# A change to a kernel

A Trainium2 kernel in raw Bass. Each change is traced through the code before it is run; then its result is given, and at the end why.

## The inputs

From the reference program:

~~~python
kernel_name = 'mk_conv_seq_d2_conv_nchw256_r4_4a30dc'
~~~

The reference program's inputs, by name, type and shape:

~~~text
x: float32 [8, 64, 32, 32]
L0_conv_ln1_scale: float32 [64]
L0_conv_ln1_bias: float32 [64]
L0_conv_w_qkv: float32 [64, 192]
L0_conv_b_qkv: float32 [192]
L0_conv_w_proj: float32 [64, 64]
L0_conv_b_proj: float32 [64]
L0_conv_rel_bias_table: float32 [225, 8]
L0_conv_ln2_scale: float32 [64]
L0_conv_ln2_bias: float32 [64]
L0_conv_w_mlp1: float32 [64, 256]
L0_conv_b_mlp1: float32 [256]
L0_conv_w_mlp2: float32 [256, 64]
L0_conv_b_mlp2: float32 [64]
L1_conv_pw1_w: float32 [64, 64]
L1_conv_pw1_b: float32 [64]
L1_conv_fc1_w: float32 [128, 64]
L1_conv_fc1_b: float32 [128]
L1_conv_fc2_w: float32 [64, 128]
L1_conv_fc2_b: float32 [64]
L1_conv_off_w: float32 [6, 64]
L1_conv_off_b: float32 [6]
L1_conv_dw3: float32 [64, 1, 3, 3]
L1_conv_dw5: float32 [64, 1, 5, 5]
L1_conv_dw7: float32 [64, 1, 7, 7]
L1_conv_pw_w: float32 [64, 192]
L1_conv_pw_b: float32 [64]
~~~

## The kernel

This version passes the check below. Parts that the changes do not touch are left out, as marked.

~~~python
import numpy as np
import concourse.bass as bass
from concourse import mybir
from contextlib import ExitStack
B, C, H, W = 8, 64, 32, 32
WS, NH, HD = 8, 8, 8
NB4 = B // 2
PIX = H * W
COLS = NB4 * PIX
G = 512
NG = COLS // G
NW = G // (WS * WS)
T = WS * WS
# ... lines 14 to 25 left out
GATES = ((0, 1), (1, 1), (2, NB4 - 2))
# ... lines 27 to 58 left out
_WEIGHTS = {"vec": 16, "proj_w": 128, "mlp2_w": 2 * C, "pw1_w": 128, "fc1_w": 2 * C, "fc2_w": C, "off_w": 6,
            "off_bias": 6, "fc2_bias": C, "fuse_w": 3 * C, "taps": 3 * NTAP}
_RAW = {"qkv": 3 * 128, "proj": 128, "mlp1": HIDDEN}
# ... lines 62 to 72 left out
def conv_seq_kernel(nc, d, out):
    F32, F32R = mybir.dt.float32, mybir.dt.float32r
    ALU, ACT, AX = mybir.AluOpType, mybir.ActivationFunctionType, mybir.AxisListType
    ctx = ExitStack()
    with ctx:
# ... lines 78 to 88 left out
        x1 = x2 = x
# ... lines 90 to 93 left out
        vec = weight("vec")
        proj_w = weight("proj_w")
        mlp2_w = weight("mlp2_w").rearrange("p (f c) -> p f c", f=2)
        pw1_w, fc1_w, fc2_w, off_w = (weight(n) for n in ("pw1_w", "fc1_w", "fc2_w", "off_w"))
# ... lines 98 to 107 left out
        square_logvar = sb("square_logvar", [128, 2, G])
        square, logvar = square_logvar[:, 0, :], square_logvar[:, 1, :]
        square_logvar2 = sb("square_logvar2", [128, 2, G])
# ... lines 111 to 114 left out
        h_sum = sb("h_sum", [128, NG])
# ... lines 116 to 119 left out
        q_heads = at("q_heads", [128, 2, NH, G], F32R)
        k_blocks = at("k_blocks", [128, 2, 2, 2, NW // 2, 2 * T], F32R)
        k_heads = at("k_heads", [128, NH, G], F32R)
# ... lines 123 to 127 left out
        k_parts = at("k_parts", [128, 2, 2, 2, G // 2], F32R)
        q_parts = at("q_parts", [128, 2, 2, G], F32R)
        normed, rstd = (at(n, [128, G]) for n in ("normed", "rstd"))
        attended, rstd2 = (at(n, [128, G]) for n in ("attended", "rstd2"))
        projected = square2
        inv_sum = at("inv_sum", [128, 2 * 4 * T // 32, 2])
        parts = at("parts", [128, 2, G], F32R)
# ... lines 135 to 146 left out
        before_v = 2 * NH * G + 8 * G + NH * G + 4 * G + NW * 128 + NH * T + NW * NH * T
        small = sb("small", [128, before_v - 2 * NB4 * PIMG - 4 * SIMG - 2 * NKT * 128])
        hidden = sb("hidden", [128, 2, 4, G])
# ... lines 150 to 155 left out
        conv_w1 = sb("conv_w1", [128, 2, NKT, 128], F32R)
# ... lines 157 to 170 left out
        psum = ctx.enter_context(nc.psum_tensor("psum", [128, 8, 512], F32))
        NORM, MISC0, MISC1, MAX0, PROB0, PV = 0, 1, 2, 3, 5, 7
        VAR2_LAST = 2
        S = {n: sem(n) for n in (
# ... lines 175 to 179 left out
            "dv_normed", "dv_k_low", "dv_q_low", "k_heads_in", "q_blocked", "q_blocks_in", "k_blocks_in0", "k_blocks_in1", "q_heads_in0", "q_heads_in1", "dv_max", "dv_maxt", "dv_minus", "dv_turned", "dv_inv", "dv_ratios", "dv_att", "dv_x1", "dv_normed2",
            "pe_mlp1", "pe_mlp2", "pe_pw1", "ac_gelu", "ac_relu", "dv_x2", "dv_hsum",
# ... lines 182 to 184 left out
        HIDDEN0, MLP, PW1, GATE, CONV0 = 3, 1, (7, 2), 0, 3
        def x_view(g, s):
            base = g * G + s * (G // 2)
            return x[:, bass.ds(base, G // 2)].rearrange("p (a w b) -> p w a b", a=WS, b=WS)
        def stripe(t, s):
            return t[:, s * (G // 2):(s + 1) * (G // 2)].rearrange("p (w a b) -> p w a b", a=WS, b=WS)
        def image_rows(part, n, b4, half):
            img = images[:, part, bass.ds(b4, 1), :].rearrange("p b (y x) -> p (b y) x", x=PW)
            return img[:, PAD + half * 16:PAD + half * 16 + 16, PAD:PAD + W]
        def taps_window(w, m):
            o = (TAP - KERNELS[m]) // 2
            return w.rearrange("p (h x) o -> p h x o", x=TAP)[:, :, o:TAP - o, :]
        def factors(b4, bh, m):
            o = (TAP - KERNELS[m]) // 2
            shape = [128, NKT // TAP, KERNELS[m], C]
            tap = tap_w[:, m, bass.ds(2 * b4 + bh, 1), :]
            tap = tap.rearrange("p b (h x) -> p (b h) x", x=TAP)[:, :, o:TAP - o]
            return tap.unsqueeze(3).to_broadcast(shape), fuse_w[:, m, :].unsqueeze(1).unsqueeze(1).to_broadcast(shape)
        def odd_row_weights(copy, bh, part, shifts):
            w = conv_w[bh][:, part].bitcast(F32)
            for shift in shifts:
                if shift > 0:
                    ins = copy(conv_w[bh][shift * KS:(shift + 1) * KS, part, :, C:], w[(shift - 1) * KS:shift * KS, :, 0:C])
                else:
# ... lines 209 to 214 stand in the diff
        def low_part(engine, whole, high, low):
            return engine.tensor_tensor(low, whole, high.bitcast(F32), ALU.subtract)
        def low_of_x(engine, n):
            for s in range(2):
                ins = low_part(engine, x_view(n, s), stripe(parts[:, 0, :], s), stripe(parts[:, 1, :], s))
            ins.then_inc(S["x_low"], 1)
        def low_of_x1(engine, c):
            engine.wait_ge(S["ac_x1"], c + 1)
            low_part(engine, x1[:, bass.ds(c * G, G)], parts[:, 0, :], parts[:, 1, :]).then_inc(S["x1_low"], 1)
        def low_of_square2(engine, c):
            engine.wait_ge(S["ac_sq2"], c + 1)
            low_part(engine, square2, parts[:, 0, :], parts[:, 1, :]).then_inc(S["square2_low"], 1)
        def low_of_square(engine):
            low_part(engine, square, parts[:, 0, :], parts[:, 1, :]).then_inc(S["square_low"], 1)
        def halves(t):
            return t.rearrange("p (s c) -> p s c", s=2)
# ... lines 231 to 233 left out
        def of_half(t, half):
            return t[:, half * (NH // 2):(half + 1) * (NH // 2), :]
        def not_in_half(half):
            a = _AT["not_in_half"][0] + half
# ... lines 238 to 240 left out
        def bias_rows(rel, half, windows):
            rel = of_half(rel.bitcast(F32).rearrange("p (h t) -> p h t", h=NH), half)
            return rel.unsqueeze(2).to_broadcast([128, NH // 2, len(windows), T])
        def key_rows(half):
            return of_half(k_heads, half).rearrange("p h (w t) -> p h w t", t=T)
        def query_rows(part, half, windows):
            rows = of_half(q_heads[:, part], half).rearrange("p h (w t) -> p h w t", t=T)
# ... lines 248 to 251 left out
        def _(sp):
# ... lines 253 to 256 left out
            load_x(0, slice(0, G), S["x_first"])
# ... lines 258 to 260 left out
            def load_bias(n, name):
                src = bass.AP(d[name].tensor, d[name].offset, [[side * NH, WS], [NH, WS], [1, run]])
                for half in range(2):
                    rows = rel_raw[half * T:(half + 1) * T, n, :, :]
                    sp.dma_start(rows.rearrange("p f h -> p (f h)")[:, 0:run], src).then_inc(S[f"rel_in{n}"], 16)
            load_bias(0, "rel_flipped")
            load_x(0, slice(G, PIX), S["x_in0"])
# ... lines 268 to 283 left out
            def spread_queries(n, half):
                if n == 0:
                    sp.wait_ge(S[f"q_heads_set{half}"], 1 + half)
                else:
                    sp.wait_ge(S["pe_scores"], NW * (n - 1) + (half + 1) * NW // 2)
                sp.wait_ge(S["dv_q_low"], n + 1)
                some = slice(half * G // 2, (half + 1) * G // 2)
                for h in range(NH):
                    sp.dma_start(of_head(q_heads, h)[:, :, h, some].bitcast(F32), of_head(q_parts, h)[:, n % 2, :, some].bitcast(F32)
                                 ).then_inc(S[f"q_heads_in{half}"], 16)
# ... lines 294 to 304 left out
            def copy_images(b4, bh):
                sp.wait_ge(S["po_images"], NBORDER + 2 * b4 + 2)
                for r in range(SHIFTS):
                    src = images[bh * C:bh * C + KS, :, bass.ds(b4, 1), r * PW:r * PW + SIMG].rearrange("p l b f -> p (l b) f")
                    sp.dma_start(shifted[r * KS:(r + 1) * KS, bh, :, :].bitcast(F32), src.bitcast(F32)).then_inc(S[f"shift_in{bh}"], 16)
            def store(b4, bh):
                sp.wait_ge(S["dv_result"], 2 * b4 + bh + 1)
                sp.dma_start(out[bass.ds(bh * NB4 + b4, 1), :, :].rearrange("b c f -> (b c) f"),
                             x2[bh * C:(bh + 1) * C, bass.ds(b4 * PIX, PIX)]).then_inc(S["out_done"], 16)
# ... lines 314 to 324 left out
        def _(pool):
# ... lines 326 to 344 left out
            def key_blocks(n, par, s):
                pool.wait_ge(S["pe_scores"], NW * (n - 1) + (s + 1) * NW // 2)
                pool.wait_ge(S["dv_k_low"], n + 1)
                for hh, bh, r in QUADRANTS:
                    pool.dma_start(k_blocks[r, hh, s, :, :, bh * T:(bh + 1) * T].bitcast(F32).rearrange("p l w t -> p (l w) t"),
                                   k_parts[r, par, s].bitcast(F32).rearrange("p l (w t) -> p (l w) t", t=T)).then_inc(S[f"k_blocks_in{s}"], 16)
            def query_blocks(n, par):
                pool.wait_ge(S["ac_q_high"], n + 1)
                pool.wait_ge(S["pe_max"], NW * n)
                for hh, bh, r in QUADRANTS:
                    pool.dma_start(q_blocks[r, hh, :, bh * T:(bh + 1) * T].bitcast(F32),
                                   q_parts[r, par, 0, :].bitcast(F32).rearrange("p (w t) -> p w t", t=T)).then_inc(S["q_blocks_in"], 16)
            def step(g, nxt, far, after, prev, par):
                if far is not None:
                    low_of_next_square(far)
                if nxt is not None:
                    key_blocks(nxt, 1 - par, 0)
# ... lines 362 to 364 left out
                if nxt is not None:
                    key_blocks(nxt, 1 - par, 1)
                if after is not None:
                    low_of_next_x(after)
                if far is not None:
                    query_blocks(far, par)
# ... lines 371 to 383 left out
            step(NG - 1, None, None, None, NG - 2, 1)
            pool.wait_ge(S["pe_scores"], NW * NG)
            every = images[:].rearrange("p l b f -> p (l b) f").bitcast(F32)
            edge = PAD * PW + PAD
            pool.memset(every[:, :, 0:edge], 0.0).then_inc(S["po_images"], 1)
            pool.memset(every[:, :, edge + W:edge + W + (H - 1) * PW].rearrange("p i (y x) -> p i y x", x=PW)[:, :, :, 0:2 * PAD], 0.0
                        ).then_inc(S["po_images"], 1)
            pool.memset(every[:, :, PIMG - edge:], 0.0).then_inc(S["po_images"], 1)
            pool.wait_ge(S["pe_pv"], 2 * NG)
            pool.memset(ones, 1.0).then_inc(S["zeroed"], 1)
            def low_image(n, b4, half):
                pool.wait_ge(S["ac_relu"], n + 1)
                pool.tensor_tensor(image_rows(1, n, b4, half), relu_out[:, half, :].rearrange("p (y x) -> p y x", x=W),
                                   image_rows(0, n, b4, half).bitcast(F32), ALU.subtract).then_inc(S["po_images"], 1)
            def no_row(bh):
                pool.memset(conv_w[bh][0:KS, :, 0:TAP, C:].bitcast(F32), 0.0).then_inc(S["po_no_row"], 1)
# ... lines 400 to 407 stand in the diff
            act.dma_start(consts[:, 0:NFIRST], d["consts"][:, 0:NFIRST]).then_inc(S["center_in"], 16)
            act.dma_start(vec, d["weights"][:, 0:_WAT["vec"][1]]).then_inc(S["qkv_in"], 16)
            nqkv = _RAT["qkv"][1]
            act.dma_start(raw[:, 0:nqkv], d["raw"][:, 0:nqkv]).then_inc(S["qkv_in"], 16)
            def load_tables(which):
                act.add_instruction(mybir.InstLoadActFuncSet(name=nc.get_next_instruction_name(),
                                                             engine=mybir.EngineType.Activation, act_func_set_id=which))
            LN_AND_EXP, GELU = 6, 10
            load_tables(LN_AND_EXP)
            act.wait_ge(S["center_in"], 16)
            act.activation(v_blocks[:].rearrange("p a (b c) -> p (a b) c", c=32),
                           const("sum_columns").unsqueeze(1).to_broadcast([128, 2 * NW * NH, 32]), ACT.Copy).then_inc(S["v_set"], 1)
            def high_of_x(n):
                for s in range(2):
                    ins = act.copy(stripe(parts[:, 0, :], s), x_view(n, s))
                ins.then_inc(S["x_high"], 1)
# ... lines 424 to 432 left out
            def evacuate_k(n, par):
# ... lines 434 to 439 left out
                act.activation(k_parts[:, par, :, 0, :], halves(psum[:, MISC1, :]), ACT.Identity, bias=qkv_bias[:, 1:2]).then_inc(S["ac_k_high"], 1)
            def evacuate_q(n, par):
# ... lines 442 to 447 left out
                act.activation(q_parts[:, par, 0, :], psum[:, MISC0, :], ACT.Identity, bias=q_bias[:, 0:1]).then_inc(S["ac_q_high"], 1)
# ... lines 449 to 454 left out
            def evacuate_v(n, par):
                act.wait_ge(S["pe_v"], n + 1)
                vb = v_blocks[:, par, :].rearrange("p (w two h e) -> p w two h e", two=2, h=NH, e=32)
# ... lines 458 to 468 left out
            def high_of_x1(c):
                act.wait_ge(S["dv_x1"], c + 1)
                act.copy(parts[:, 0, :], x1[:, bass.ds(c * G, G)]).then_inc(S["ac_x1"], 1)
# ... lines 472 to 475 left out
            def inverse_deviation2(c):
# ... lines 477 to 479 left out
                if not (isinstance(c, int) and c == 0):
                    act.wait_ge(S["dv_normed2"], 2 * c)
                act.activation(rstd2[:], logvar2, ACT.Exp, scale=-0.5).then_inc(S["ac_rstd2"], 1)
            def step(g, nxt, far, after, prev, par):
                exponentials(g, 0)
                if nxt is not None:
                    evacuate_v(nxt, 1 - par)
# ... lines 487 to 505 left out
                if far is not None:
                    evacuate_k(far, par)
# ... lines 508 to 511 left out
                if far is not None:
                    evacuate_q(far, par)
            square_of_centered(0)
            act.wait_ge(S["eps_set"], 1)
            act.dma_start(weights[:, _WAT["vec"][1]:], d["weights"][:, _WAT["vec"][1]:]).then_inc(S["weights_in"], 16)
            inverse_deviation(0)
            act.wait_ge(S["consts_in"], 16)
            for half in range(2):
                ins = act.activation(k_blocks[:, half, :, 0], reversal().rearrange("p (s w) t -> p s w t", s=2), ACT.Copy, scale=not_in_half(half))
# ... lines 521 to 530 left out
            def late_bias(part, rel):
                late = range(NW // 2, NW)
                for half in range(2):
                    ins = act.activation(query_rows(part, half, late), bias_rows(rel, half, late), ACT.Copy, scale=not_in_half(half))
# ... lines 535 to 544 left out
            step(0, 1, 2, 3, None, 0)
            act.wait_ge(S["x_in2"], 32)
            step(1, 2, 3, 4, 0, 1)
            act.wait_ge(S["x_in3"], 32)
            with act.Fori(1, NG // 2 - 2) as i:
                step(2 * i, 2 * i + 1, 2 * i + 2, 2 * i + 3, 2 * i - 1, 0)
                step(2 * i + 1, 2 * i + 2, 2 * i + 3, 2 * i + 4, 2 * i, 1)
            step(NG - 4, NG - 3, NG - 2, NG - 1, NG - 5, 0)
            step(NG - 3, NG - 2, NG - 1, None, NG - 4, 1)
            step(NG - 2, NG - 1, None, None, NG - 3, 0)
            step(NG - 1, None, None, None, NG - 2, 1)
            def gelu(n, par, blocks=range(4)):
                for m in blocks:
                    act.wait_ge(S["pe_mlp1"], 4 * n + m + 1)
                    act.activation(hidden[:, par, m, :], psum[:, HIDDEN0 + m, :], ACT.Gelu,
                                   bias=mlp1_bias[:, m % 2:m % 2 + 1]).then_inc(S["ac_gelu"], 1)
# ... lines 561 to 567 stand in the diff
            def gate(k):
                mem, n = gates[k], 2 * GATES[k][1]
                act.wait_ge(S["gate_dve"], k * GATE_STEPS + 5)
                act.activation(mem["score_tanh"][0:n], mem["score_row"][0:n], ACT.Tanh, scale=0.5).then_inc(S["gate_act"], 1)
                act.wait_ge(S["gate_dve"], k * GATE_STEPS + 6)
                act.activation(mem["offset"], mem["offset"], ACT.Tanh).then_inc(S["gate_act"], 1)
                act.wait_ge(S["gate_act"], k * GATE_ACT + 2)
                act.activation(mem["gain"], mem["offset"], ACT.Tanh, scale=0.5).then_inc(S["gate_act"], 1)
                act.activation(mem["shift"], mem["offset"], ACT.Tanh).then_inc(S["gate_act"], 1)
            def even_high(u, bh):
                act.wait_ge(S["dv_whole"], u + 1)
                if not (isinstance(u, int) and u < 2):
                    act.wait_ge(S["pe_conv"], u - 1)
                act.copy(conv_w[bh][:, 0, :, 0:C], whole_w[:, bh]).then_inc(S["ac_high"], 1)
                act.wait_ge(S["ac_high"], u + 1)
            def high_weights(u, bh):
                even_high(u, bh)
                odd_row_weights(act.copy, bh, 0, range(SHIFTS)).then_inc(S["ac_odd_high"], 1)
                act.wait_ge(S["low_weights"], u + 1)
                odd_row_weights(act.copy, bh, 1, range(2)).then_inc(S["ac_odd"], 1)
            gelu(0, 0)
            act.wait_ge(S["pe_pv"], 2 * NG)
            gelu(1, 1, range(0, 2))
            evacuate_projection(NG - 1)
            gelu(1, 1, range(2, 4))
            high_of_x1(NG - 1)
            gelu(2, 0, range(0, 2))
# ... lines 595 to 605 stand in the diff
            gelu(5, 1)
            relu(3, 1, 1)
            gelu(6, 0)
            relu(4, 2, 0)
            even_high(0, 0)
            odd_row_weights(act.copy, 0, 0, range(1, 2))
            gelu(7, 1)
            relu(5, 2, 1)
            odd_row_weights(act.copy, 0, 0, (0, 2, 3)).then_inc(S["ac_odd_high"], 1)
            relu(6, 3, 0)
            gate(1)
            even_high(1, 1)
            odd_row_weights(act.copy, 1, 0, range(SHIFTS)).then_inc(S["ac_odd_high"], 1)
            relu(7, 3, 1)
            act.wait_ge(S["low_weights"], 2)
            odd_row_weights(act.copy, 1, 1, range(2)).then_inc(S["ac_odd"], 1)
# ... lines 622 to 628 left out
        def _(pe):
            def over_channels(bank, which):
                for part in range(2):
                    ins = pe.matmul(psum[:, bank, :], center_average[:, which, :], parts[:, part, :], start=part == 0, stop=part == 1)
# ... lines 633 to 659 left out
            def scores_for_max(n, w):
# ... lines 661 to 666 left out
                elif w == 1:
                    pe.wait_ge(S["ac_v"], 4 * (n + 1))
                elif w == 2:
# ... lines 670 to 674 left out
                for hh in range(2):
                    ins = pe.matmul(max_bank(w)[:, hh * G // 2:(hh + 1) * G // 2], q_blocks[:, hh, w, :],
# ... lines 677 to 681 left out
            def scores(g, w):
# ... lines 683 to 692 left out
                bank = psum[:, PROB0 + w % 2, :]
                pe.matmul(bank, pick[:, w, :], minus_max[:, :, :], start=True, stop=False)
                for hh in range(2):
                    for k_part, q_part in ((0, 0), (0, 1), (1, 0)):
                        ins = pe.matmul(bank[:, hh * G // 2:(hh + 1) * G // 2], k_blocks[:, hh, w // (NW // 2), k_part, w % (NW // 2), :],
                                        of_half(q_heads[:, q_part], hh)[:, :, w * T:(w + 1) * T], start=False, stop=hh + k_part == 2)
                ins.then_inc(S["pe_scores"], 1)
            def weighted_values(g, quad, par):
# ... lines 701 to 704 left out
                for p in range(4):
                    for hh in range(2):
                        for j in range(4):
# ... lines 708 to 710 left out
                            ins = pe.matmul(psum[32 * j:32 * j + 32, PV, column:column + T], v_blocks[:, par, at:at + 32],
# ... lines 712 to 724 left out
            def variance2(c):
                pe.wait_ge(S["square2_low"], c + 1)
                bank = MISC0
                if isinstance(c, int) and c == NG - 1:
                    pe.wait_ge(S["ac_proj"], NG)
                    bank = VAR2_LAST
                elif isinstance(c, int) and c + 3 >= NG:
# ... lines 732 to 735 left out
                over_channels(bank, 1).then_inc(S["pe_var2"], 1)
            def step(g, nxt, far, prev, par):
# ... lines 738 to 754 left out
                weighted_values(g, 0, par)
# ... lines 756 to 769 left out
                weighted_values(g, 1, par)
# ... lines 771 to 775 left out
            for m in range(3):
                ins = pe.matmul(psum[:, PV, m:m + 1], qkv_raw[:, m, :], vec[:, 1:2], start=True, stop=True)
# ... lines 778 to 784 left out
            for f in range(2):
                pe.matmul(psum[:, PV, 3 + f:4 + f], mlp1_raw[0:C, f * 128:(f + 1) * 128], vec[0:C, 3:4], start=True, stop=True)
# ... lines 787 to 801 left out
            with pe.Fori(1, NG // 2 - 2) as i:
                step(2 * i, 2 * i + 1, 2 * i + 2, 2 * i - 1, 0)
                step(2 * i + 1, 2 * i + 2, 2 * i + 3, 2 * i, 1)
            step(NG - 4, NG - 3, NG - 2, NG - 5, 0)
            step(NG - 3, NG - 2, NG - 1, NG - 4, 1)
            step(NG - 2, NG - 1, None, NG - 3, 0)
            step(NG - 1, None, None, NG - 2, 1)
            def mlp1(n, blocks=range(4)):
                pe.wait_ge(S["dv_normed2"], 2 * n + 2)
                for m in blocks:
                    bh, f = m // 2, m % 2
                    if n > 0:
                        pe.wait_ge(S["ac_gelu"], 4 * n + m - 3)
                    for part in range(2):
                        ins = pe.matmul(psum[:, HIDDEN0 + m, :], mlp1_w[:, part, f * 128:(f + 1) * 128],
                                        normed2[:, bh, bass.ds(n * G, G)], start=part == 0, stop=part == 1)
# ... lines 818 to 840 stand in the diff
                pe.matmul(psum[:, GATE, 8:8 + 6 * n], ones, mem["off_products"].rearrange("p b t -> p (b t)"), start=True, stop=True)
                pe.matmul(psum[:, GATE, 0:n], fc1_w, gaps[:, 0, 2 * GATES[k][0]:2 * GATES[k][0] + n], start=True,
                          stop=True).then_inc(S["gate_pe"], 1)
            def gate_scores(k):
                mem, n = gates[k], 2 * GATES[k][1]
                pe.wait_ge(S["gate_dve"], k * GATE_STEPS + 4)
                pe.matmul(psum[0:n, GATE, 64:64 + C], mem["fc1_out"], fc2_w, start=True, stop=True).then_inc(S["gate_pe"], 1)
            def gate_spread(k):
                mem, n = gates[k], 2 * GATES[k][1]
                a = _AT["batch_of_row"][0]
                pe.wait_ge(S["gate_dve"], k * GATE_STEPS + 11)
                pe.matmul(psum[:, GATE, 128:128 + n * C], ones[0:n, :], mem["diag"][0:n], start=True, stop=True)
                pe.matmul(psum[:, GATE, 0:n], mem["score_rep"][0:n], consts[0:n, a:a + n], start=True, stop=True).then_inc(S["gate_pe"], 1)
            mlp1(0)
            mlp1(1, range(0, 2))
            projection(NG - 1)
            mlp1(1, range(2, 4))
            mlp2(0, 0)
            mlp1(2)
            centered2(NG - 1)
            mlp2(1, 1)
            variance2(NG - 1)
            pointwise1(0, 0)
            mlp1(3)
# ... lines 865 to 889 stand in the diff
                    for part in range(2 - w_part):
                        img = shifted[:, bh, part, :].rearrange("p (y x) -> p y x", x=PW)
                        ins = pe.matmul(psum[:, CONV0 + bh, :], conv_w[bh][:, w_part, t, :], img[:, y:y + H - 1:2, x0:x0 + W],
                                        start=t == 0 and w_part + part == 0, stop=t == NKT - 1 and w_part == 1)
                return ins
            def high_passes(b4, bh, tiles=range(NKT)):
                u = 2 * b4 + bh
                if tiles[0] == 0:
                    pe.wait_ge(S["po_no_row"], bh + 1)
                    pe.wait_ge(S["ac_odd_high"], u + 1)
                    pe.wait_ge(S[f"shift_in{bh}"], 16 * SHIFTS * (b4 + 1))
                    if not (isinstance(b4, int) and b4 == 0):
                        pe.wait_ge(S["dv_result"], u - 1)
                passes(bh, 0, tiles)
            def low_passes(b4, bh):
                u = 2 * b4 + bh
# ... lines 906 to 910 left out
            gate_spread(1)
            pointwise1(7, 1)
# ... lines 913 to 915 left out
            gate_means(2)
            high_passes(0, 1, range(TAP, NKT))
            gate_scores(2)
            low_passes(0, 1)
            high_passes(1, 0)
            gate_spread(2)
# ... lines 922 to 929 left out
        def _(dve):
# ... lines 931 to 940 left out
            dve.tensor_scalar(qkv_w[:, 0, :], qkv_raw[:, 0, :], vec[:, 0:1], SCALE, ALU.mult, ALU.mult)
            dve.tensor_scalar(qkv_w[:, 1:3, :], qkv_raw[:, 1:3, :], vec[:, 0:1], None, ALU.mult)
# ... lines 943 to 945 left out
            dve.tensor_tensor(qkv_bias[:], psum[:, PV, 0:3], vec[:, 4:7], ALU.add).then_inc(S["dv_qkv_bias"], 1)
            dve.wait_ge(S["dv_qkv_bias"], 1)
            dve.tensor_scalar(q_bias[:], qkv_bias[:, 0:1], SCALE, None, ALU.mult).then_inc(S["qkv_ready"], 1)
            def other_weights():
                dve.wait_ge(S["raw_in"], 16)
                dve.wait_ge(S["pe_biases"], 1)
                dve.tensor_scalar(mlp1_raw, mlp1_raw, vec[:, 2:3], None, ALU.mult).then_inc(S["dv_scaled"], 1)
# ... lines 953 to 956 left out
                dve.tensor_tensor(mlp1_bias[:], psum[:, PV, 3:5], vec[:, 11:13], ALU.add)
                dve.tensor_tensor(proj_bias[:], psum[:, PV, 5:6], vec[:, 7:8], ALU.add).then_inc(S["weights_ready"], 1)
            def query_constants():
                dve.wait_ge(S["consts_in"], 16)
                for half in range(2):
                    ins = dve.tensor_scalar(q_blocks[:, half], reversal(), not_in_half(half), None, ALU.mult)
                ins.then_inc(S["q_blocks_set"], 1)
            def bias_with_keys():
                for half in range(2):
                    ins = dve.tensor_scalar(key_rows(half), bias_rows(rel_flipped, half, range(NW)), not_in_half(half), None, ALU.mult)
                ins.then_inc(S["k_heads_set"], 1)
            def bias_with_queries():
                early = range(NW // 2)
                for part, rel in enumerate((rel_high, rel_low)):
                    dve.wait_ge(S["dv_rel_low" if part else "dv_rel_high"], 1)
                    for half in range(2):
                        ins = dve.tensor_scalar(query_rows(part, half, early), bias_rows(rel, half, early), not_in_half(half), None, ALU.mult)
# ... lines 974 to 984 left out
            def k_low(n, par):
                dve.wait_ge(S["ac_k_high"], n + 1)
                dve.scalar_tensor_tensor(k_parts[:, par, :, 1, :], halves(psum[:, MISC1, :]), qkv_bias[:, 1:2],
                                         k_parts[:, par, :, 0, :].bitcast(F32), ALU.add, ALU.subtract).then_inc(S["dv_k_low"], 1)
            def q_low(n, par):
                dve.wait_ge(S["ac_q_high"], n + 1)
                dve.scalar_tensor_tensor(q_parts[:, par, 1, :], psum[:, MISC0, :], q_bias[:, 0:1],
                                         q_parts[:, par, 0, :].bitcast(F32), ALU.add, ALU.subtract).then_inc(S["dv_q_low"], 1)
            def take_maximum(n, w):
                dve.wait_ge(S["pe_max"], NW * n + w + 1)
                dve.tensor_reduce(maxima[:, w * NH:(w + 1) * NH], max_bank(w).rearrange("p (h t) -> p h t", t=T),
                                  AX.X, ALU.max).then_inc(S["dv_max"], 1)
# ... lines 997 to 1009 left out
            def divide_by_sums(g, quad):
# ... lines 1011 to 1014 left out
                blocks = 4 * T // 32
                for hh in range(2):
                    mine = slice(hh * blocks, (hh + 1) * blocks)
                    ins = dve.tensor_tensor(by_query[:, 0:blocks, 2 * hh:2 * hh + 2, :], by_query[:, mine, 0:2, :],
                                            inv_sum[:, mine, :].unsqueeze(3).to_broadcast([128, blocks, 2, HD]), ALU.mult)
                ins.then_inc(S["dv_ratios"], 1)
                dve.wait_ge(S["dv_ratios"], n)
                dve.transpose(attended[:, quad * 4 * T:(quad + 1) * 4 * T], by_query[:, 0:blocks].rearrange("p n k d -> p (n k d)")
                              ).then_inc(S["dv_att"], 1)
            def add_residual(c):
                dve.wait_ge(S["ac_proj"], c + 1)
                for s in range(2):
                    ins = dve.tensor_tensor(x_view(c, s), stripe(projected, s), x_view(c, s), ALU.add)
                ins.then_inc(S["dv_x1"], 1)
            def normalise2(c):
                dve.wait_ge(S["ac_rstd2"], c + 1)
                dve.tensor_tensor(rstd2[:], psum[:, NORM, :], rstd2[:], ALU.mult).then_inc(S["dv_whole2"], 1)
# ... lines 1032 to 1038 stand in the diff
                    r = slice(bh * C, (bh + 1) * C)
                    ins = dve.tensor_copy(normed2[r, bh, bass.ds(c * G, G)], rstd2[r, :])
                ins.then_inc(S["dv_high2"], 1)
            def low_of_normed2(c, bh):
                dve.wait_ge(S["dv_high2"], c + 1)
                r, other = slice(bh * C, (bh + 1) * C), slice((1 - bh) * C, (2 - bh) * C)
                low_part(dve, rstd2[r, :], normed2[r, bh, bass.ds(c * G, G)], normed2[other, bh, bass.ds(c * G, G)]
                         ).then_inc(S["dv_normed2"], 1)
            def step(g, nxt, far, prev, older, par):
                if older is not None:
                    high_of_normed2(older)
                    for bh in range(2):
                        low_of_normed2(older, bh)
                if prev is not None:
                    add_residual(prev)
                turn_values(g, 0)
# ... lines 1055 to 1063 left out
                if far is not None:
                    k_low(far, par)
                turn_values(g, 1)
                divide_by_sums(g, 1)
                if far is not None:
                    q_low(far, par)
# ... lines 1070 to 1086 left out
            step(0, 1, 2, None, None, 0)
            step(1, 2, 3, 0, None, 1)
            with dve.Fori(1, NG // 2 - 2) as i:
                step(2 * i, 2 * i + 1, 2 * i + 2, 2 * i - 1, 2 * i - 2, 0)
                step(2 * i + 1, 2 * i + 2, 2 * i + 3, 2 * i, 2 * i - 1, 1)
            step(NG - 4, NG - 3, NG - 2, NG - 5, NG - 6, 0)
            step(NG - 3, NG - 2, NG - 1, NG - 4, NG - 5, 1)
            step(NG - 2, NG - 1, None, NG - 3, NG - 4, 0)
            step(NG - 1, None, None, NG - 2, NG - 3, 1)
            add_residual(NG - 1)
            high_of_normed2(NG - 2)
            low_of_x1(dve, NG - 1)
            add_mlp(0)
            low_of_square2(dve, NG - 1)
            for bh in range(2):
                low_of_normed2(NG - 2, bh)
# ... lines 1103 to 1109 stand in the diff
                mem, (b0, nb) = gates[k], GATES[k]
                dve.wait_ge(S["zeroed"], NZERO)
                dve.wait_ge(S["dv_hsum"], 2 * (b0 + nb))
                dve.wait_ge(S["ac_relu"], 2 * (b0 + nb))
                for i, sums in enumerate((h_sum, r_sum)):
                    ins = dve.tensor_reduce(mem["pooled"][:, i, :], sums[:, 2 * b0:2 * (b0 + nb)].rearrange("p (b s) -> p b s", s=2),
                                            AX.X, ALU.add)
                ins.then_inc(S["gate_dve"], 1)
                step_done(k, 1)
                for bh in range(2):
                    r = slice(bh * C, (bh + 1) * C)
                    at = slice(2 * b0 + bh, 2 * (b0 + nb), 2)
                    dve.tensor_scalar(gaps[r, 1, at], mem["pooled"][r, 1, :], 1.0 / PIX, None, ALU.mult)
                    ins = dve.tensor_scalar(gaps[r, 0, at], mem["pooled"][r, 0, :], 1.0 / PIX, vec[r, 9:10], ALU.mult, ALU.add)
                ins.then_inc(S["gate_dve"], 1)
                step_done(k, 2)
                full = [128, 2 * nb, 6]
                dve.tensor_tensor(mem["off_products"], gaps[:, 1, 2 * b0:2 * (b0 + nb)].unsqueeze(2).to_broadcast(full),
                                  off_w.unsqueeze(1).to_broadcast(full), ALU.mult).then_inc(S["gate_dve"], 1)
            def gate_hidden(k):
                mem, n = gates[k], 2 * GATES[k][1]
                dve.wait_ge(S["gate_pe"], k * GATE_PE + 1)
                dve.tensor_scalar(mem["fc1_out"], psum[:, GATE, 0:n], vec[:, 13:14], 0.0, ALU.add, ALU.max).then_inc(S["gate_dve"], 1)
            def gate_scores(k):
                mem, n = gates[k], 2 * GATES[k][1]
                row = mem["score_row"][0:n]
                dve.wait_ge(S["gate_pe"], k * GATE_PE + 2)
                dve.tensor_tensor(row, psum[0:n, GATE, 64:64 + C], fc2_bias[0:n], ALU.add).then_inc(S["gate_dve"], 1)
                dve.tensor_tensor(mem["offset"], psum[:, GATE, 8:8 + 6 * n].rearrange("p (b t) -> p b t", t=6),
                                  off_bias.unsqueeze(1).to_broadcast([128, n, 6]), ALU.add).then_inc(S["gate_dve"], 1)
            def gate_spread(k):
                mem, n = gates[k], 2 * GATES[k][1]
                row, tanh, below = (mem[m][0:n] for m in ("score_row", "score_tanh", "below"))
                a = _AT["batch_of_row"][0]
                step_done(k, 6)
                dve.tensor_scalar(below, row, 0.0, None, ALU.min).then_inc(S["gate_dve"], 1)
                dve.wait_ge(S["gate_act"], k * GATE_ACT + 1)
                dve.tensor_scalar(tanh, tanh, 0.5, 0.5, ALU.mult, ALU.add).then_inc(S["gate_dve"], 1)
                step_done(k, 8)
                dve.scalar_tensor_tensor(row, tanh, 0.5, below, ALU.max, ALU.add).then_inc(S["gate_dve"], 1)
                step_done(k, 9)
                dve.tensor_copy(mem["score_rep"][0:n], row[:, 0:KS].unsqueeze(1).to_broadcast([n, SHIFTS, KS])).then_inc(S["gate_dve"], 1)
                dve.tensor_tensor(mem["diag"][0:n], row.unsqueeze(1).to_broadcast([n, n, C]),
                                  consts[0:n, a:a + n].unsqueeze(2).to_broadcast([n, n, C]), ALU.mult).then_inc(S["gate_dve"], 1)
            def gate_mask(k):
# ... lines 1155 to 1166 left out
                dve.tensor_tensor(greater, greater, equal, ALU.add).then_inc(S["gate_dve"], 1)
                step_done(k, 15)
                dve.tensor_reduce(mem["rank"], greater, AX.X, ALU.add).then_inc(S["gate_dve"], 1)
                step_done(k, 16)
                dve.tensor_scalar(mem["rank"], mem["rank"], float(KS), None, ALU.is_lt).then_inc(S["gate_dve"], 1)
            def gate_taps(k):
                mem, n = gates[k], 2 * GATES[k][1]
                mine = tap_w[:, :, 2 * GATES[k][0]:2 * GATES[k][0] + n, :]
                dve.wait_ge(S["gate_act"], k * GATE_ACT + 4)
                dve.tensor_scalar(mem["gain"], mem["gain"], 0.5, 1.5, ALU.mult, ALU.add).then_inc(S["gate_dve"], 1)
# ... lines 1177 to 1179 left out
                dve.tensor_tensor(mine, taps.unsqueeze(2).to_broadcast(full), by_kernel(mem["gain"], 0), ALU.mult
# ... lines 1181 to 1184 left out
                dve.tensor_tensor(mine, mine, by_kernel(mem["shift"], 1), ALU.add).then_inc(S["gate_dve"], 1)
                step_done(k, 21)
                dve.tensor_tensor(mine, mine, mem["live"], ALU.mult).then_inc(S["gate_dve"], 1)
                step_done(k, 22)
            def products(b4, bh):
                dve.tensor_tensor(taps_window(whole_w[:, bh], 2), *factors(b4, bh, 2), ALU.mult)
                dve.tensor_tensor(product5[:], *factors(b4, bh, 1), ALU.mult)
                dve.tensor_tensor(product3[:], *factors(b4, bh, 0), ALU.mult).then_inc(S["dv_product"], 1)
            def add_products(b4, bh):
# ... lines 1194 to 1196 left out
                dve.tensor_tensor(window, window, product5[:], ALU.add).then_inc(S["dv_product"], 1)
                dve.wait_ge(S["dv_product"], 2 * u + 2)
                window = taps_window(whole_w[:, bh], 0)
                dve.tensor_tensor(window, window, product3[:], ALU.add).then_inc(S["dv_whole"], 1)
            def whole_weights(b4, bh):
                products(b4, bh)
                add_products(b4, bh)
            def low_even(b4, bh):
                dve.wait_ge(S["ac_high"], 2 * b4 + bh + 1)
                low_part(dve, whole_w[:, bh], conv_w[bh][:, 0, :, 0:C], conv_w[bh][:, 1, :, 0:C]).then_inc(S["low_weights"], 1)
            def low_odd(b4, bh, shifts=range(2, SHIFTS)):
                dve.wait_ge(S["low_weights"], 2 * b4 + bh + 1)
                odd_row_weights(dve.tensor_copy, bh, 1, shifts).then_inc(S["dv_odd"], 1)
            def low_weights(b4, bh):
                low_even(b4, bh)
                low_odd(b4, bh)
            def result(b4, bh):
                dve.wait_ge(S["pe_conv"], 2 * b4 + bh + 1)
                r = slice(bh * C, (bh + 1) * C)
                image = x2[r, bass.ds(b4 * PIX, PIX)].rearrange("p (y two x) -> p y two x", two=2, x=W)
                for parity in range(2):
                    rows = image[:, :, parity, :]
                    made = psum[parity * C:(parity + 1) * C, CONV0 + bh, :].rearrange("p (y x) -> p y x", x=W)
# ... lines 1220 to 1255 stand in the diff
            gate_mask(1)
            gate_taps(1)
            pool_image(7, 3, 1)
            gate_means(2)
            whole_weights(1, 0)
            gate_hidden(2)
            result(0, 0)
            low_weights(1, 0)
            whole_weights(1, 1)
            gate_scores(2)
            gate_spread(2)
            result(0, 1)
            low_weights(1, 1)
            gate_mask(2)
            gate_taps(2)
            for b4 in range(2, NB4):
# ... lines 1272 to 1285 left out
def _layout(inputs):
# ... lines 1287 to 1304 left out
    vec = [(r, 0, by_channel) for r in halves] + [(hh * 64 + bh * 32, 4, qk_bias[hh]) for hh in range(2) for bh in range(2)] + [(0, 11, a[L0 + "b_mlp1"].reshape(2, 128).T), (0, 13, a[L1 + "fc1_b"].reshape(128, 1))]
    table = a[L0 + "rel_bias_table"]
    return {
        "x": a["x"].reshape(B, C, PIX),
        "consts": _constants(),
        "weights": _pack(_WEIGHTS, {
            "vec": vec,
            "proj_w": proj_rows,
            "mlp2_w": [(0, 0, a[L0 + "w_mlp2"].reshape(2, 128, C).transpose(1, 0, 2))],
            "pw1_w": [(r, r, a[L1 + "pw1_w"].T) for r in halves],
# ... lines 1315 to 1322 left out
        "raw": _pack(_RAW, {
# ... lines 1324 to 1326 left out
            "mlp1": [(r, 0, w_mlp1) for r in halves],
# ... lines 1328 to 1343 left out
~~~

## The check

Each version is built for the chip and then run in the instruction-level simulator with its race detector on. The run must end, and the outputs must be finite and agree with the reference within bounds. A version can fail by a data race, a semaphore race, a deadlock, NaN or inf, wrong values, a read of memory that it has not written, or a refusal by the build. The simulator fills memory that was never written with NaN and refuses most reads of bytes that still belong to an earlier tile. The race detector takes semaphore waits and drains, with what follows from them, as order. Queue order serves between TensorE's matmuls and transposes, except in the row-tile case below; on another engine it does not order a compute instruction's write after an earlier compute instruction's read, whatever the distance. It also counts as data races, when nothing orders them, two engines on one PSUM bank and 32-partition quadrant, reads included; two matmuls from different row tiles of one tiling mode into one bank and quadrant; and two Pool instructions in which different Q7 cores both read or both write the same 16 partitions, the cores being counted from each operand's start partition. A wait on an engine's compute instruction covers its earlier compute instructions. Most reads of SBUF or PSUM bytes last written under another tensor's name are refused, padding included.

## Change 1, to the kernel above

~~~diff
--- before.py
+++ after.py
@@ -209,6 +209,10 @@
                     ins = copy(conv_w[bh][0:KS, part, TAP:, C:], w[128 - KS:, 0:TAP, 0:C])
             return ins
         GATE_STEPS, GATE_PE, GATE_ACT = 22, 3, 4
+        def pointwise_bank(n):
+            return PW1[0] if n == 0 or n % 2 else PW1[1]
+        def mlp_bank(n):
+            return MLP if n < NG - 1 else HIDDEN0 + 2
         MAX_BANKS = (MAX0, MAX0 + 1, MISC1)
         def max_bank(w):
             return psum[:, MAX_BANKS[w % len(MAX_BANKS)], :]
@@ -400,8 +404,8 @@
             no_row(0)
             for n in range(NG):
                 low_image(n, n // 2, n % 2)
-                if n == 2:
-                    pool.wait_ge(S["pe_mlp1"], 4 * (NG // 2))
+                if n == 3:
+                    pool.wait_ge(S["dv_normed2"], 2 * NG)
                     no_row(1)
         @block.scalar
         def _(act):
@@ -561,7 +565,7 @@
             def relu(n, b4, half):
                 act.wait_ge(S["pe_pw1"], n + 1)
                 act.wait_ge(S["po_images"], n + NBORDER - 1)
-                bank = psum[:, PW1[half], :]
+                bank = psum[:, pointwise_bank(n), :]
                 act.activation(relu_out[:, half, :], bank, ACT.Relu, bias=vec[:, 9:10], accum_out=r_sum[:, n:n + 1])
                 act.activation(image_rows(0, n, b4, half), bank.rearrange("p (y x) -> p y x", x=W), ACT.Relu,
                                bias=vec[:, 9:10]).then_inc(S["ac_relu"], 1)
@@ -595,11 +599,11 @@
             square_of_centered2(NG - 1)
             gelu(2, 0, range(2, 4))
             relu(0, 0, 0)
+            gelu(3, 1)
+            relu(1, 0, 1)
             load_tables(LN_AND_EXP)
             inverse_deviation2(NG - 1)
             load_tables(GELU)
-            relu(1, 0, 1)
-            gelu(3, 1)
             gelu(4, 0)
             gate(0)
             relu(2, 1, 0)
@@ -818,23 +822,28 @@
                     ins.then_inc(S["pe_mlp1"], 1)
             def mlp2(n, par):
                 pe.wait_ge(S["ac_log2"], NG - 1)
-                if n > 0:
+                if n == NG - 1:
+                    pe.wait_ge(S["ac_gelu"], 4 * NG)
+                elif n > 0:
                     pe.wait_ge(S["dv_x2"], n)
                 for f in range(2):
                     for bh in range(2):
                         if f == 0:
                             pe.wait_ge(S["ac_gelu"], 4 * n + 2 * bh + 2)
-                        ins = pe.matmul(psum[bh * C:(bh + 1) * C, MLP, :], mlp2_w[:, f, :], hidden[:, par, 2 * bh + f, :],
+                        ins = pe.matmul(psum[bh * C:(bh + 1) * C, mlp_bank(n), :], mlp2_w[:, f, :], hidden[:, par, 2 * bh + f, :],
                                         start=f == 0, stop=f == 1)
                 ins.then_inc(S["pe_mlp2"], 1)
             def pointwise1(n, half):
                 pe.wait_ge(S["dv_x2"], n + 1)
                 if n == 1:
+                    pe.wait_ge(S["ac_relu"], 1)
+                    pe.wait_ge(S["dv_hsum"], 1)
+                if n == 2:
                     pe.wait_ge(S["ac_log2"], NG)
-                if n > 1:
+                if n > 2:
                     pe.wait_ge(S["ac_relu"], n - 1)
                     pe.wait_ge(S["dv_hsum"], n - 1)
-                pe.matmul(psum[:, PW1[half], :], pw1_w, x2[:, bass.ds(n * G, G)], start=True, stop=True).then_inc(S["pe_pw1"], 1)
+                pe.matmul(psum[:, pointwise_bank(n), :], pw1_w, x2[:, bass.ds(n * G, G)], start=True, stop=True).then_inc(S["pe_pw1"], 1)
             def gate_means(k):
                 mem, n = gates[k], 2 * GATES[k][1]
                 pe.wait_ge(S["gate_dve"], k * GATE_STEPS + 3)
@@ -865,25 +874,25 @@
             pointwise1(1, 1)
             mlp2(2, 0)
             mlp1(4)
+            mlp2(3, 1)
+            pointwise1(2, 0)
             gate_means(0)
-            pointwise1(2, 0)
+            mlp1(5, range(0, 2))
             gate_scores(0)
-            mlp2(3, 1)
-            mlp1(5, range(0, 2))
-            gate_spread(0)
             mlp1(5, range(2, 4))
             pointwise1(3, 1)
+            gate_spread(0)
             mlp2(4, 0)
             mlp1(6)
             pointwise1(4, 0)
             mlp2(5, 1)
             mlp1(7)
             pointwise1(5, 1)
+            mlp2(6, 0)
             gate_means(1)
-            mlp2(6, 0)
+            mlp2(7, 1)
             pointwise1(6, 0)
             gate_scores(1)
-            mlp2(7, 1)
             def passes(bh, w_part, tiles):
                 for t in tiles:
                     y, x0 = t // TAP * SHIFTS, t % TAP
@@ -1032,7 +1041,7 @@
             def add_mlp(n):
                 dve.wait_ge(S["pe_mlp2"], n + 1)
                 mine = x2[:, bass.ds(n * G, G)]
-                dve.scalar_tensor_tensor(mine, psum[:, MLP, :], vec[:, 8:9], mine, ALU.add, ALU.add).then_inc(S["dv_x2"], 1)
+                dve.scalar_tensor_tensor(mine, psum[:, mlp_bank(n), :], vec[:, 8:9], mine, ALU.add, ALU.add).then_inc(S["dv_x2"], 1)
             def high_of_normed2(c):
                 dve.wait_ge(S["dv_whole2"], c + 1)
                 for bh in range(2):
@@ -1103,7 +1112,7 @@
             add_mlp(1)
             def pool_image(n, b4, half):
                 dve.wait_ge(S["ac_relu"], n + 1)
-                dve.tensor_reduce(h_sum[:, bass.ds(n, 1)], psum[:, PW1[half], :], AX.X, ALU.add).then_inc(S["dv_hsum"], 1)
+                dve.tensor_reduce(h_sum[:, bass.ds(n, 1)], psum[:, pointwise_bank(n), :], AX.X, ALU.add).then_inc(S["dv_hsum"], 1)
             def step_done(k, n):
                 dve.wait_ge(S["gate_dve"], k * GATE_STEPS + n)
             def gate_means(k):
@@ -1220,36 +1229,36 @@
                     ins = dve.scalar_tensor_tensor(rows, made, vec[parity * C:(parity + 1) * C, 10:11], rows, ALU.add, ALU.add)
                 ins.then_inc(S["dv_result"], 1)
             pool_image(0, 0, 0)
+            add_mlp(2)
+            pool_image(1, 0, 1)
             normalise2(NG - 1)
+            gate_means(0)
+            add_mlp(3)
+            gate_hidden(0)
             high_of_normed2(NG - 1)
+            gate_scores(0)
+            gate_spread(0)
             for bh in range(2):
                 low_of_normed2(NG - 1, bh)
-            pool_image(1, 0, 1)
-            gate_means(0)
-            add_mlp(2)
-            gate_hidden(0)
-            gate_scores(0)
-            gate_spread(0)
-            add_mlp(3)
             pool_image(2, 1, 0)
+            add_mlp(4)
             gate_mask(0)
             gate_taps(0)
-            add_mlp(4)
+            products(0, 0)
             pool_image(3, 1, 1)
-            products(0, 0)
+            add_mlp(5)
             add_products(0, 0)
-            add_mlp(5)
+            gate_means(1)
             pool_image(4, 2, 0)
-            gate_means(1)
+            add_mlp(6)
             products(0, 1)
-            add_mlp(6)
             gate_hidden(1)
             low_even(0, 0)
             add_products(0, 1)
             pool_image(5, 2, 1)
+            add_mlp(7)
             gate_scores(1)
             gate_spread(1)
-            add_mlp(7)
             low_odd(0, 0, range(SHIFTS))
             pool_image(6, 3, 0)
             low_weights(0, 1)
~~~

### Trace

**Step 1. Hunks in order.**
- `pointwise_bank(n)`: n = 0,1,3,5,7 → bank 7; n = 2,4,6 → bank 2. `mlp_bank(n)`: n = 0..6 → bank 1; n = 7 → bank 5.
- Pool: `no_row(1)` moves from n == 2 to n == 3; its wait changes from `pe_mlp1` 16 to `dv_normed2` 16 (NG = 4096/512 = 8).
- `relu` and `pool_image` read, and `pointwise1` writes, `pointwise_bank(n)`.
- ACT: `gelu(3, 1)` and `relu(1, 0, 1)` move ahead of the table reload and `inverse_deviation2(7)`.
- `mlp2`/`add_mlp` use `mlp_bank(n)`; `mlp2(7)` waits for `ac_gelu` 32 instead of `dv_x2` 7.
- `pointwise1`: n = 1 waits for `ac_relu` 1 and `dv_hsum` 1; n = 2 for `ac_log2` 8; n > 2 for n-1 of the first two.
- The PE and DVE tails are reordered.

**Step 2. Banks 7 and 2.** Is every overwrite held behind its readers? `pointwise1(1)` rewrites bank 7, read for n = 0 by `relu(0)` and `pool_image(0)`; `ac_relu` ≥ 1 and `dv_hsum` ≥ 1 cover both. `pointwise1(2)` is the first to write bank 2 after `variance2(7)` (`VAR2_LAST = 2`), and `ac_log2` ≥ 8 is the wait that formerly stood at n == 1 for the same bank. `pointwise1(3)`, bank 7: values 2 and 2 cover the n = 1 readers. `pointwise1(4)`, bank 2: values 3 and 3 cover n = 2. `pointwise1(7)`, bank 7: values 6 and 6 cover n = 5. `pool_image(n)` waits for `ac_relu` n+1, so DVE and ACT never read one bank together: `relu(n+1)` sits in the other bank, or for n = 0 behind `dv_hsum` 1 through `pointwise1(1)`. The bank table holds for all eight trips.

**Step 3. Bank 5 for `mlp2(7)`.** Bank 5 is `HIDDEN0 + 2`, written by `mlp1(7)` m = 2 and read by `gelu(7, 1)`. `pe.wait_ge(S["ac_gelu"], 4 * NG)` is 32, the last gelu, so the reads are over. Convolutions use `CONV0 + bh` = 3 and 4, hence `add_mlp(7)` reading bank 5 meets no later writer in the printed code. Bank 1 is not rewritten while `add_mlp(6)` may still read it. Banks 3 and 4 are taken only after `ac_odd_high`, which ACT issues behind `gelu(7, 1)`.

**Step 4. `hidden` reuse.** `gelu(3, 1)` writes parity 1, read by `mlp2(1, 1)`. It waits for `pe_mlp1` 13 to 16; `mlp1(3)` stands after `mlp2(1, 1)` on PE, and the Trainium skill's tensor engine page says matmuls start and complete in program order. Likewise `mlp1(5)` follows `mlp2(3)`, `mlp1(6)` follows `mlp2(4)`, and `mlp1(7)` follows `mlp2(5)`.

**Step 5. ACT moves.** Which table set is active for the moved gelu? `gelu(2, 0, range(2, 4))` and `relu(0, 0, 0)` stand directly before with no load between, and `load_tables(LN_AND_EXP)` now follows `relu(1)`. Could `relu_out` half 1 lie over something `inverse_deviation2(7)` still needs? The address lines are left out. `relu(1)` waits for `pe_pw1` 2, and on PE that is behind `variance2(7)`, which waited for `square2_low` 8, so squared data is already consumed. In the earlier order `relu(1)` was not held behind `normalise2(7)`'s read of `rstd2` either, so the printed lines show no new exposure there.

**Step 6. `no_row(1)`.** Is the dropped `pe_mlp1` 16 still implied? `dv_normed2` = 16 comes from `low_of_normed2(7)`, after `add_mlp(3)`, which waited for `pe_mlp2` 4. `mlp2(3)` follows `mlp1(4)` on PE, so `pe_mlp1` ≥ 20 follows. The new wait also covers the last `rstd2` reads, which formerly came through `add_mlp(2)` standing behind them. `low_image(3)` has waited for `ac_relu` 4, more than before. The new wait is therefore a superset.

**Step 7. GATE is bank 0, as is NORM.** PE `gate_means(0)` waits for `gate_dve` 3. DVE issues `gate_means(0)` after `normalise2(7)`, the last DVE reader of NORM; `high_of_normed2(7)` reads `rstd2` only. `gate_means(1)` needs `gate_dve` 25, after DVE's `gate_mask(0)` and `gate_taps(0)`. Does gate memory share bytes with `rstd2`, now live during `gate_means(0)`? Its placement is left out; `small` is sized to end at `before_v`, which suggests it precedes the later scratch, and nothing printed shows an overlap.

**Step 8. Deadlock run, first half.** ACT `relu(0)`, `gelu(3)` (PE `mlp1(3)` needs `ac_gelu` 9..12, from gelu(2)). DVE `pool_image(0)` gives `dv_hsum` 1; PE `pointwise1(1)` passes with `dv_x2` 2. ACT `relu(1)`, then `inverse_deviation2(7)`, needing `pe_var2` 8 and `dv_normed2` 14: both earlier. PE `mlp2(2)`, `mlp1(4)`, `mlp2(3)` (`dv_x2` 3 from `add_mlp(2)`, which now precedes `pool_image(1)`), then `pointwise1(2)`. DVE `normalise2(7)`, `gate_means(0)` (hsum 2, relu 2), `add_mlp(3)`, `gate_hidden(0)`. PE `gate_scores(0)` follows `mlp1(5)` blocks 0,1, needing `ac_gelu` 17,18 from `gelu(4)`, ahead of `gate(0)` on ACT. DVE `gate_spread(0)` needs `gate(0)`'s first increment, which needs `gate_dve` 5. PE `gate_spread(0)` comes behind `pointwise1(3)`, whose waits (x2 4, relu 2, hsum 2) are met. No cycle appears.

**Step 9. Second half.** `pool_image(2)` needs `relu(2)`, which needs `po_images` 4 at NBORDER 3, that is `low_image(0)`. `mlp1(7)` needs `dv_normed2` 16 and `gelu(6)`. `gelu(7)` stands behind `even_high(0, 0)`, needing `dv_whole` 1: `add_products(0, 0)` follows `add_mlp(5)`, fed by `mlp2(5)`. PE `gate_means(1)` needs DVE's gate 1 means, after `pool_image(3)`. `mlp2(7)` gets `ac_gelu` 32 with no need of `pointwise1(6)`. `pool_image(5)` needs `relu(5)` (pw1 6), and `add_mlp(7)` needs `pe_mlp2` 8; both are ahead of `gate_scores(1)` on PE, which needs only `pointwise1(6)` (x2 7, relu 5, hsum 5). `relu(6)` needs `low_image(4)`, after the Pool wait for `dv_normed2` 16, long met. It runs through.

**Step 10. DVE reuse.** `products(0, 1)` rewrites `product5` and `product3` after `add_products(0, 0)` reads them. Between them stands `gate_means(1)`, whose `step_done(1, 1)` waits on a later DVE instruction and so covers those reads. `gate_means(0)` reads `h_sum` behind `dv_hsum` 2. The `rstd2` chain keeps `dv_whole2` and `dv_high2`.

**Step 11. Forecast.** No fault was found. The riskiest new access is `pointwise1(1)` writing bank 7 straight after n = 0; `pe.wait_ge(S["dv_hsum"], 1)` beside `ac_relu` 1 closes it. What remains is memory placement in unseen lines. The version is expected to pass.

Verdict before the run: it passes the check (chance of passing: 90 in 100).

### Result

The version passed the check. It also gave the right result on a Trainium2 chip.

## Why change 1 passed

A near version failed with a data race:

~~~text
RaceCondition: Single-core race (core 0)
WRITE(conv_w1) without proper synchronization with prior op READ(rstd2) which is DVE instruction #297, but this WRITE is only synchronized with DVE instructions through #291.
Prior Instruction I-3964 : DVE TensorTensor wait:S[dv_high2]>=8 out=[dt.float32r@normed2_set+527872:[[8192, 64], [1, 512]]] in=[dt.float32@rstd2_set:[[512, 64], [1, 512]], dt.float32@normed2_set+3584:[[8192, 64], [1, 512]]] op=AluOpType.subtract  update:S[dv_normed2]++1
Current Instruction I-652 :  PL Memset wait:S[pe_mlp1]>=16 out=[dt.float32@conv_w1_set+64:[[3584, 32], [1792, 2], [128, 7], [1, 64]]] mode=Const constant=0  update:S[po_no_row]++1
~~~

From that version to this one:

~~~diff
--- before.py
+++ after.py
@@ -405,6 +405,6 @@
             for n in range(NG):
                 low_image(n, n // 2, n % 2)
-                if n == 2:
-                    pool.wait_ge(S["pe_mlp1"], 4 * (NG // 2))
+                if n == 3:
+                    pool.wait_ge(S["dv_normed2"], 2 * NG)
                     no_row(1)
         @block.scalar
~~~

The weak place is Pool's `no_row(1)`, which zeroes rows of `conv_w1`. The message shows that those bytes overlap `rstd2`. In the kernel before the change `low_of_normed2(NG - 1)`, the last reader of `rstd2`, stood before `add_mlp(2)` and `gate_scores(0)` on DVE. `low_image(2)` reaches both: it waits for `ac_relu` 3, `relu(2)` needs `pointwise1(2)` with `dv_x2` 3, and `relu(2)` stands behind `gate(0)`.

The change puts that reader after `gate_spread(0)`. The near version kept `pe_mlp1` 16 at n == 2. Its memset I-652 was ordered only through DVE #291, likely the last instruction of `gate_scores(0)`: the five of `gate_spread(0)` then fill 292 to 296. The reader is #297, I-3964, which waits for `dv_high2` 8 and so belongs to chunk 7.

`pool.wait_ge(S["dv_normed2"], 2 * NG)` is 16. Each of eight chunks adds two, so 16 means that both halves of chunk 7 have read `rstd2`. The rule comes from the check: engines are ordered only by waits and drains and what follows from them. The skill's architecture page agrees that the engines run in parallel and synchronise through semaphores.

The trace in hindsight. The forecast was right. Step 6 decided it: it says the new wait covers "the last `rstd2` reads, which formerly came through `add_mlp(2)`", and the recount agrees: `relu(2)` needs `dv_x2` 3, and `dv_normed2` ends at 16. One clause of step 9 is false: `gate_scores(1)` on PE does not need "only `pointwise1(6)`", since it also waits for `gate_dve` 26, which `gate_hidden(1)` raises on DVE. That call stands before `pool_image(5)` and `add_mlp(7)`, so the finding of no deadlock is unchanged. Step 11 ranked `pointwise1(1)` as riskiest; the near version's run points to `no_row(1)` instead. Steps 5 and 7 rested on left-out addresses, and step 7's placement of `small` was a guess; the pass leaves no race in the simulator there. Apart from that clause, the bank, `hidden` and deadlock counts of steps 2 to 4, 8 and 9 recount correctly.

To carry over. When a change moves the last read of a buffer later on one engine, find every write by another engine to bytes that overlap it. Check that its wait still covers the moved read in the new order, by a semaphore that the moved read itself or a later compute instruction of its engine raises, or by what follows from other waits and drains, rather than only through the old order.
